# A change to a kernel

A Trainium2 kernel in raw Bass. Each change is traced through the code before it is run; then its result is given, and at the end why.

## The inputs

The reference program's inputs, by name, type and shape:

~~~text
x: float32 [16, 256, 320]
ctx_2048: float32 [16, 256, 512]
fside_S_0: float32 [256]
L0_xattn_Wq: float32 [320, 320]
L0_xattn_Wk: float32 [512, 320]
L0_xattn_Wv: float32 [512, 320]
L0_xattn_Wk_ip: float32 [512, 320]
L0_xattn_Wv_ip: float32 [512, 320]
L0_xattn_Wout: float32 [320, 320]
L0_xattn_bout: float32 [320]
L1_xattn_W_q: float32 [320, 320]
L1_xattn_W_k: float32 [512, 320]
L1_xattn_W_v: float32 [512, 320]
L1_xattn_W_k_ip: float32 [512, 320]
L1_xattn_W_v_ip: float32 [512, 320]
L1_xattn_W_out: float32 [320, 320]
L1_xattn_b_out: float32 [320]
~~~

## The kernel

This version passes the check below. Parts that the changes do not touch are left out, as marked.

~~~python
from contextlib import ExitStack
import concourse.bass as bass
from concourse import mybir
F32 = mybir.dt.float32
BF16 = mybir.dt.bfloat16
ALU = mybir.AluOpType
ACT = mybir.ActivationFunctionType
AX = mybir.AxisListType
B, S, C, CD, H, D = 16, 256, 320, 512, 20, 16
T = 256
HG = 4
SLOT = 32
CC = [(0, 107), (107, 107), (214, 106)]
MT = [(0, 128), (128, 128), (256, 64)]
KC = CD // 128
Q_PARTS = (0, 0, 0, 1, 1, 2)
K_PARTS = (0, 1, 2, 0, 1, 0)
KQ = 16 * len(Q_PARTS)
NATK = KQ
TRK = KQ + 4
LEAD = 11
SCALE = float(D) ** -0.5
EPS = 1e-12
class Plan:
    ENGINES = ("sync", "gpsimd", "scalar", "vector", "tensor")
    def __init__(self, per):
        self.ops = {e: [] for e in self.ENGINES}
        self.count, self.at, self.seen = {}, {}, {e: {} for e in self.ENGINES}
        self.period, self.per = -1, per
        self.starts = {}
    def start(self, period):
        self.period = period
        self.starts[period] = dict(self.count)
    def op(self, eng, fn, need=(), done=None, step=1):
        waits = []
        for label in need:
            if label is None:
                continue
            if label not in self.at:
                idx = label[1][0] if isinstance(label[1], tuple) else label[1]
                assert idx < 0, label
                continue
            kind, value = self.at[label]
            if self.seen[eng].get(kind, 0) < value:
                self.seen[eng][kind] = value
                waits.append((kind, value))
        if done is not None:
            kind, idx = done
            self.count[kind] = self.count.get(kind, 0) + step
            self.at[done] = (kind, self.count[kind])
            self.at[(kind.rstrip("01"), idx)] = (kind, self.count[kind])
            done = kind
        self.ops[eng].append((self.period, tuple(waits), fn, done, step))
    def same(self, p, q, grow):
        for e in self.ENGINES:
            a = [o for o in self.ops[e] if o[0] == p]
            b = [o for o in self.ops[e] if o[0] == q]
            if len(a) != len(b):
                return False
            for x, y in zip(a, b):
                if x[3] != y[3] or [w[0] for w in x[1]] != [w[0] for w in y[1]]:
                    return False
                if any(v + (q - p) * grow.get(k, 0) != w for (k, v), (_, w) in zip(x[1], y[1])):
                    return False
        return True
    def emit(self, nc, ctx):
        last = max(self.starts)
        first = None
        for f in range(1, last):
            grow = {k: self.starts[f + 1].get(k, 0) - self.starts[f].get(k, 0) for k in self.count}
            ends = [p for p in range(f + 1, last) if all(self.same(f, q, grow) for q in range(f + 1, p + 1))]
            if ends:
                first, end = f, ends[-1]
                break
        assert first is not None and end - first >= 4, (first, last)
        sems = {k: ctx.enter_context(nc.semaphore("s_" + k)) for k in self.count}
        block = ctx.enter_context(nc.Block())
        def run(eng, period, i):
            for p, waits, fn, done, step in self.ops[eng[0]]:
                if p != period:
                    continue
                for k, v in waits:
                    eng[1].wait_ge(sems[k], v if i is None else v + i * grow[k])
                ins = fn(eng[1], (lambda b: b) if i is None else (lambda b: b + i * self.per))
                if done is not None:
                    ins.then_inc(sems[done], step)
        def program(name, e):
            for p in range(-1, first):
                run((name, e), p, None)
            if any(o[0] == first for o in self.ops[name]):
                with e.Fori(0, end - first + 1) as i:
                    run((name, e), first, i)
            for p in range(end + 1, last + 2):
                run((name, e), p, None)
        @block.sync
        def _(e):
            program("sync", e)
            for k, v in self.count.items():
                if k.startswith("store"):
                    e.wait_ge(sems[k], v)
        @block.gpsimd
        def _(e):
            program("gpsimd", e)
        @block.scalar
        def _(e):
            program("scalar", e)
        @block.vector
        def _(e):
            program("vector", e)
        @block.tensor
        def _(e):
            program("tensor", e)
def xattn_layer(nc, ctx, first_layer, x_nat, x_t, ctx_t, mask, wq, wk, wv, wki, wvi, wout, bias,
                ident_h, sel_h, kmask_h, vmask_h, parts_h, y_nat, y_t):
    NT = 77 if first_layer else T - 4
    NI = T - NT
    L0 = first_layer
    def sb(name, shape, dt=F32):
        return ctx.enter_context(nc.sbuf_tensor(name + ("_0" if L0 else "_1"), shape, dt))
    def bank(name):
        return ctx.enter_context(nc.psum_tensor(name + ("_0" if L0 else "_1"), [128, 512], F32))
    WQ = sb("WQ", [128, 3, C])
    WO = sb("WO", [128, 3, C])
    WK, WKI, WV, WVI = (sb(n, [128, KC, C]) for n in ("WK", "WKI", "WV", "WVI"))
    BIAS = sb("BIAS", [128, C])
    IDENT = sb("IDENT", [128, 128])
    MASK = sb("MASK", [128, 2])
    XT = sb("XT", [128, 2, 3, S])
    CT = sb("CT", [128, 2, KC, T])
    XN = sb("XN", [128, 2, 2, C])
    QKF = sb("QKF", [128, 3, 2 * S])
    RES = sb("RES", [128, 2 * S])
    PARTS = sb("PARTS", [128, 3, 3, 2 * S], BF16)
    QS = sb("QS", [TRK, 2, H, S], BF16)
    KS = sb("KS", [TRK, 2, H, T], BF16)
    MX = sb("MX", [128, 2, 2, 8])
    NH = sb("NH", [8, 2, 2, S], BF16)
    NP = 8
    P = sb("P", [128, NP, 2 * S])
    PVS = sb("PVS", [128, 2 * S])
    ON = sb("ON", [128, 2, 2, 2, H * SLOT])
    HS = sb("HS", [128, 2, C])
    HT = sb("HT", [128, 3, S])
    Y = sb("Y", [128, 2, C])
    XB = sb("XB", [128, 2, C])
    R1 = sb("R1", [128, 2, 2, H])
    VB = sb("VB", [128, 2, 2, H, SLOT])
    if L0:
        VA = sb("VA", [NT, 2, H, SLOT])
        CZ = sb("CZ", [128, KC, 128])
        IPONE = sb("IPONE", [128, H])
        G0 = sb("G0", [NT, T])
        TPM = sb("TPM", [128, 4, 2])
        TP = sb("TP", [128, 2, NT])
        TPN = sb("TPN", [128, 2, NT])
        TPT = sb("TPT", [NT, S])
        SN = sb("SN", [128, 2, 2, NI])
        ST = sb("ST", [128, 2, 2 * S])
        TMP = sb("TMP", [128, 2, 2, NI])
        TA = sb("TA", [128, 2, 2 * S])
        YT = sb("YT", [128, 3, S])
    else:
        GL = sb("GL", [128, 2, 3, 128])
        E21 = sb("E21", [128, SLOT])
        ONES = sb("ONES", [128, 128])
        ZP = sb("ZP", [128, NP, 2 * S])
        SQ = sb("SQ", [128, KC, 4])
        CIP = sb("CIP", [128, KC, 80])
        RN = sb("RN", [128, 3, 4])
        RNI = sb("RNI", [128, 2, 4])
        KMASK = sb("KMASK", [128, 8, 4])
        KBD = sb("KBD", [128, 3, 8, 4])
        VMASK = sb("VMASK", [80, C])
        VIP = sb("VIP", [80, 2, C])
        SC = sb("SC", [128, 2, 2, 80])
        HALF = sb("HALF", [128, 2, H])
        NRM = sb("NRM", [128, 4, 2, H])
        FU = sb("FU", [128, 6, 2, 80])
        FM = sb("FM", [128, 4, 2, H])
        PT = sb("PT", [80, S])
    NAT = [bank(f"NAT{k}") for k in range(2)]
    TR = [bank(f"TR{k}") for k in range(2)]
    PV = bank("PV")
    n_misc = 3 if L0 else 2
    MISC = [bank(f"MISC{k}") for k in range(n_misc)]
    if not L0:
        GP = bank("GP")
    pl = Plan(2)
    op = pl.op
    qk_bank = {}
    misc_state = {"n": 0, "last": [None] * n_misc}
    def misc():
        k = misc_state["n"] % n_misc
        misc_state["n"] += 1
        return k, misc_state["last"][k]
    def free_after(k, label):
        misc_state["last"][k] = label
    def setup():
        n_w = 0
        def load(dst, src):
            op("sync", lambda e, bx: e.dma_start(dst, src), done=("w", 0), step=16)
        for c, (c0, cn) in enumerate(CC):
            load(WQ[0:cn, c, :], wq[c0:c0 + cn, :])
            load(WO[0:cn, c, :], wout[c0:c0 + cn, :])
        for w_sb, w_dr in ((WK, wk), (WKI, wki), (WV, wv), (WVI, wvi)):
            load(w_sb[:, :, :], w_dr.rearrange("(k p) n -> p k n", p=128))
        load(BIAS[:, :], bias)
        load(IDENT[:, :], ident_h)
        load(MASK[:, :], mask)
        for par in range(2):
            load(KS[KQ:TRK, par, :, :], sel_h)
        if not L0:
            load(KMASK[:, :, :], kmask_h)
            load(VMASK[:, :], vmask_h)
        ms = lambda ap, v: op("vector", lambda e, bx: e.memset(ap, v), done=("init", 0))
        ms(QS[KQ:TRK, :, :, :], 0.0)
        ms(VB[:, :, :, :, :], 0.0)
        if L0:
            ms(VA[:, :, :, :], 0.0)
            op("vector", lambda e, bx: e.memset(VA[:, :, :, D:D + 1], 1.0), need=[("init", 0)], done=("init", 0))
            ms(G0[:, :], 0.0)
            ms(CZ[:, :, :], 0.0)
            load(IPONE[:, :], vmask_h)
            op("vector", lambda e, bx: e.tensor_copy(VB[:, :, 0, :, D], IPONE[:, :].unsqueeze(1).broadcast_to([128, 2, H])),
               need=[("w", 0), ("init", 0)], done=("init", 0))
            op("vector", lambda e, bx: e.memset(VB[:, :, 1, :, D:D + 1], 1.0), need=[("init", 0)], done=("init", 0))
        else:
            ms(KS[0:KQ, :, :, NT:T], 0.0)
            ms(GL[:, :, :, :], 0.0)
            ms(E21[:, :], 0.0)
            ms(ONES[:, :], 1.0)
            ms(HALF[:, :, :], 0.5)
            ms(KBD[:, :, :, :], 0.0)
            op("vector", lambda e, bx: e.memset(E21[:, 21:22], 1.0), need=[("init", 0)], done=("init", 0))
            op("vector", lambda e, bx: e.memset(VB[:, :, 0, :, D:D + 1], 1.0), done=("init", 0))
            op("vector", lambda e, bx: e.memset(VB[0:NT - 128, :, 1, :, D:D + 1], 1.0), done=("init", 0))
        op("tensor", lambda e, bx: e.transpose(MISC[0][:, 0:128], IDENT[:, :], IDENT[:, :]),
           need=[("w", 0), ("init", 0)], done=("warm", 0))
    READY = [("w", 0), ("init", 0)]
    def loads(b):
        p = b % 2
        for c, (c0, cn) in enumerate(CC):
            op("sync", lambda e, bx, c=c, c0=c0, cn=cn: e.dma_start(XT[0:cn, p, c, :], x_t[bx(b), c0:c0 + cn, :]),
               need=[("qk", (b - 2, 2))], done=(f"ld{p}", b), step=16)
        op("sync", lambda e, bx: e.dma_start(CT[:, p, :, :], ctx_t[bx(b)].rearrange("(k q) t -> q k t", q=128)),
           need=[("ctlast", b - 2), ("ctpool", b - 2)], done=(f"ld{p}", b), step=16)
    def load_residual(b):
        p = b % 2
        op("sync", lambda e, bx: e.dma_start(XN[:, p, :, :], x_nat[bx(b)].rearrange("(a q) c -> q a c", q=128)),
           need=[("xb", b - 2)], done=(f"xn{p}", b), step=16)
    def group(out, pairs, need, done=None):
        for n, (lhs, rhs) in enumerate(pairs):
            op("tensor", lambda e, bx, n=n, lhs=lhs, rhs=rhs: e.matmul(
                out, lhs, rhs, start=(n == 0), stop=(n == len(pairs) - 1)),
               need=need if n == 0 else (), done=done if n == len(pairs) - 1 else None)
    def project_q(b, m):
        p, (m0, mn) = b % 2, MT[m]
        qk_bank[m], last = misc()
        group(MISC[qk_bank[m]][0:mn, 0:S], [(WQ[0:cn, c, m0:m0 + mn], XT[0:cn, p, c, :]) for c, (_, cn) in enumerate(CC)],
              READY + [("ld", b), last])
        free_after(qk_bank[m], ("qkh", (b, m)))
    def project_k(b, m):
        p, (m0, mn), k = b % 2, MT[m], qk_bank[m]
        group(MISC[k][0:mn, S:S + NT], [(WK[:, c, m0:m0 + mn], CT[:, p, c, 0:NT]) for c in range(KC)], ())
        group(MISC[k][0:mn, S + NT:S + T], [(WKI[:, c, m0:m0 + mn], CT[:, p, c, NT:T]) for c in range(KC)], (),
              ("qk", (b, m)))
        op("scalar", lambda e, bx: e.copy(QKF[0:mn, m, :], MISC[k][0:mn, :]),
           need=[("qk", (b, m)), ("parts", (b - 1, m)), ("qkfread", b - 1)], done=("qkf", (b, m)))
        op("scalar", lambda e, bx: e.copy(PARTS[0:mn, m, 0, :], MISC[k][0:mn, :]),
           need=[("spill", b - 1)], done=("qkh", (b, m)))
        op("gpsimd", lambda e, bx: e.tensor_tensor(RES[0:mn, :], QKF[0:mn, m, :], PARTS[0:mn, m, 0, :], ALU.subtract),
           need=[("qkh", (b, m)), ("parts", (b, m - 1) if m else (b - 1, 2))], done=("split", (b, m)))
    def split_rest(b, m):
        mn = MT[m][1]
        op("scalar", lambda e, bx: e.copy(PARTS[0:mn, m, 1, :], RES[0:mn, :]), need=[("split", (b, m))], done=("split2", (b, m)))
        op("gpsimd", lambda e, bx: e.tensor_tensor(PARTS[0:mn, m, 2, :], RES[0:mn, :], PARTS[0:mn, m, 1, :], ALU.subtract),
           need=[("split2", (b, m))], done=("parts", (b, m)))
    def spill_parts(b):
        p = b % 2
        for m, (m0, mn) in enumerate(MT):
            for qk in range(2):
                op("sync", lambda e, bx, m=m, m0=m0, mn=mn, qk=qk: e.dma_start(
                    parts_h[p, qk, :, m0:m0 + mn, :].rearrange("j r t -> r j t"),
                    PARTS[0:mn, m, :, qk * S:(qk + 1) * S]),
                   need=[("parts", (b, m)), ("stack", b - 2)], done=("spill", b), step=16)
    def stack_parts(b):
        p = b % 2
        for r in range(len(Q_PARTS)):
            for qk, dst, parts, n in ((0, QS, Q_PARTS, S), (1, KS, K_PARTS, T if L0 else NT)):
                op("sync", lambda e, bx, r=r, qk=qk, dst=dst, parts=parts, n=n: e.dma_start(
                    dst[16 * r:16 * r + 16, p, :, 0:n],
                    parts_h[p, qk, parts[r], :, 0:n].rearrange("(h d) t -> d h t", d=D)),
                   need=[("spill", b), ("trans", 20 * (b - 2) + 19)] + READY, done=(f"stack{p}", b), step=16)
    def project_v(b, which):
        p = b % 2
        k, last = misc()
        tag = ("vmm", (b, which))
        need = READY + [("ld", b), last] + ([("cz", b)] if L0 else [])
# ... lines 299 to 310 left out
        src = MISC[k][0:n, 0:C].rearrange("p (h d) -> p h d", d=D)
# ... lines 312 to 316 left out
    def clear_text(b):
        op("gpsimd", lambda e, bx: e.tensor_copy(CZ[:, :, NT:128], CT[:, b % 2, :, NT:128]),
           need=READY + [("ld", b), ("ctlast", b - 1)], done=("cz", b))
        pl.at[("ctpool", b)] = pl.at[("cz", b)]
# ... lines 321 to 342 left out
    def gram_text_ip(b):
        k, last = misc()
        group(MISC[k][0:NT, 0:NI], [(CT[:, b % 2, c, 0:NT], CT[:, b % 2, c, NT:T]) for c in range(KC)],
              READY + [("ld", b), last], ("g0", b))
        op("scalar", lambda e, bx: e.mul(G0[:, NT:T], MISC[k][0:NT, 0:NI], 0.5),
           need=[("g0", b), ("stmm", b - 1)] + READY, done=("g0s", b))
        free_after(k, ("g0s", b))
    def probs_t(b):
        k, last = misc()
        for a in range(2):
            op("tensor", lambda e, bx, a=a: e.transpose(MISC[k][0:NT, a * 128:(a + 1) * 128], TPN[:, a, :], IDENT[:, :]),
               need=[("tpn", b), last], done=("tpt", b))
        op("scalar", lambda e, bx: e.copy(TPT[:, :], MISC[k][0:NT, 0:S]), need=[("tpt", b), ("stmm", b - 1)], done=("tpts", b))
        free_after(k, ("tpts", b))
    def sem_natural(b):
        k, last = misc()
        for a in range(2):
            group(MISC[k][:, a * NI:(a + 1) * NI], [(TPT[:, a * 128:(a + 1) * 128], G0[:, NT:T])],
                  [("tpts", b), ("g0s", b), last], ("snmm", b))
        op("scalar", lambda e, bx: e.copy(SN[:, b % 2, :, :], MISC[k][:, 0:2 * NI].rearrange("p (a t) -> p a t", a=2)),
           need=[("snmm", b), ("max", 20 * (b - 2) + 19)], done=("sn", b))
        free_after(k, ("sn", b))
    def sem_transposed(b):
        k, last = misc()
        for a in range(2):
            group(MISC[k][:, a * S:(a + 1) * S], [(G0[:, a * 128:(a + 1) * 128], TPT[:, :])], [last], ("stmm", b))
        op("scalar", lambda e, bx: e.copy(ST[:, b % 2, :], MISC[k][:, :]),
           need=[("stmm", b), ("sadd", 20 * (b - 2) + 19)], done=("st", b))
        free_after(k, ("st", b))
    def gram(b, which):
        p = b % 2
        k, last = misc()
        need = READY + [("ld", b), last]
        if which == 0:
            group(MISC[k][:, 0:128], [(CT[:, p, c, 0:128], CT[:, p, c, 0:128]) for c in range(KC)], need)
            group(MISC[k][:, 128:132], [(CT[:, p, c, 0:128], CT[:, p, c, NT:T]) for c in range(KC)], (), ("gr", (b, 0)))
            jobs = [(GL[:, p, 0, :], MISC[k][:, 0:128], 1.0)]
            n, c0, tt = 128, 128, 0
        else:
            n, c0, tt = NT - 128, NT, 1
            group(MISC[k][0:n, 0:T], [(CT[:, p, c, 128:NT], CT[:, p, c, :]) for c in range(KC)], need, ("gr", (b, 1)))
            jobs = [(GL[0:n, p, 1, :], MISC[k][0:n, 0:128], 2.0), (GL[0:n, p, 2, 0:n], MISC[k][0:n, 128:NT], 1.0)]
        for dst, src, f in jobs:
            op("scalar", lambda e, bx, dst=dst, src=src, f=f: e.mul(dst, src, f),
               need=[("gr", (b, which)), ("gpmm", 20 * (b - 2) + 19)] + READY, done=("gl", b))
        op("scalar", lambda e, bx: e.copy(VB[0:n, p, tt, :, D + 1:D + 5],
                                          MISC[k][0:n, c0:c0 + 4].unsqueeze(1).broadcast_to([n, H, 4])),
           need=[("pv", (b - 2, 4))], done=("gl", b))
        pl.at[("gl", (b, which))] = pl.at[("gl", b)]
        free_after(k, ("gl", (b, which)))
    def ip_copies(b):
        p = b % 2
        ipc = CT[:, p, :, NT:T]
        op("gpsimd", lambda e, bx: e.tensor_tensor(SQ[:, :, :], ipc, ipc, ALU.mult),
           need=READY + [("ld", b), ("rnmm", b - 1)], done=("cip", b))
        op("gpsimd", lambda e, bx: e.tensor_copy(CIP[:, :, :].rearrange("p k (h n) -> p k h n", n=4),
                                                 ipc.unsqueeze(2).broadcast_to([128, KC, H, 4])),
           need=[("vipmm", b - 1)], done=("cip", b))
        pl.at[("ctpool", b)] = pl.at[("cip", b)]
    def ip_values(b):
        k, last = misc()
        group(MISC[k][0:80, 0:C], [(CIP[:, c, :], WVI[:, c, :]) for c in range(KC)], [("cip", b), last], ("vipmm", b))
        op("vector", lambda e, bx: e.tensor_tensor(VIP[:, b % 2, :], MISC[k][0:80, 0:C], VMASK[:, :], ALU.mult),
           need=READY + [("vipmm", b), ("ipmm", (b - 2, 1))], done=("vip", b))
        free_after(k, ("vip", b))
    def ip_norms(b):
        k, last = misc()
        group(MISC[k][:, 0:4], [(ONES[:, :], SQ[:, c, :]) for c in range(KC)], [("cip", b), last], ("rnmm", b))
        op("vector", lambda e, bx: e.tensor_copy(RN[:, 0, :], MISC[k][:, 0:4]), need=[("rnmm", b), ("rn", (b - 1, 1))], done=("rn", (b, 0)))
        free_after(k, ("rn", (b, 0)))
        op("gpsimd", lambda e, bx: e.tensor_tensor(RN[:, 1, :], RN[:, 0, :], HALF[:, 0, 0:4], ALU.pow),
           need=READY + [("rn", (b, 0)), ("rn", (b - 1, 2))], done=("rn1", b))
        op("vector", lambda e, bx: e.tensor_scalar(RN[:, 2, :], RN[:, 1, :], EPS, None, ALU.max),
           need=[("rn1", b), ("rn", (b - 1, 2))], done=("rn", (b, 1)))
        op("vector", lambda e, bx: e.reciprocal(RNI[:, b % 2, :], RN[:, 2, :]), need=[("rn", (b, 1)), ("fu", (b - 2, 0))], done=("rn", (b, 2)))
    def ip_scores(b):
        op("vector", lambda e, bx: e.tensor_tensor(
            KBD[:, 0:2, :, :], KMASK[:, :, :].unsqueeze(1).broadcast_to([128, 2, 8, 4]),
            QKF[:, 0:2, S + NT:S + T].unsqueeze(2).broadcast_to([128, 2, 8, 4]), ALU.mult),
           need=READY + [("qkf", (b, 2)), ("scmm", b - 1)], done=("kbd", b))
        op("vector", lambda e, bx: e.tensor_tensor(
            KBD[0:64, 2, :, :], KMASK[0:64, :, :], QKF[0:64, 2, S + NT:S + T].unsqueeze(1).broadcast_to([64, 8, 4]),
            ALU.mult), done=("kbd", b))
        k, last = misc()
        for a in range(2):
            for m, (_, mn) in enumerate(MT):
                w = mn // 4
                group(MISC[k][:, a * 80 + m * 32:a * 80 + m * 32 + w],
                      [(QKF[0:mn, m, a * 128:(a + 1) * 128], KBD[0:mn, m, 0:w // 4, :])],
                      [("kbd", b), last], ("scmm", b))
        pl.at[("qkfread", b)] = pl.at[("scmm", b)]
        op("vector", lambda e, bx: e.tensor_scalar(SC[:, b % 2, :, :], MISC[k][:, 0:160].rearrange("p (a n) -> p a n", a=2),
                                                   SCALE, None, ALU.mult),
           need=[("scmm", b), ("fu", (b - 2, 1))], done=("sc", b))
        free_after(k, ("sc", b))
    def maxima(s):
        b, h = divmod(s, H)
        p, k, gp, j = b % 2, s % 2, (s // HG) % 2, h % HG
        for a in range(2):
            op("tensor", lambda e, bx, a=a: e.matmul(
                NAT[k][:, a * T:(a + 1) * T], QS[0:NATK, p, h, a * 128:(a + 1) * 128], KS[0:NATK, p, h, :],
                start=True, stop=True),
               need=READY + [("stack", b), ("max", s - 2)], done=("nat", s))
        v = NAT[k][:, :].rearrange("p (a t) -> p a t", a=2)
        if L0:
            op("vector", lambda e, bx: e.tensor_tensor(TMP[:, k, :, :], v[:, :, NT:T], SN[:, p, :, :], ALU.add),
               need=[("nat", s), ("sn", b), ("max", s - 2)], done=("nadd", s))
        op("vector", lambda e, bx: e.tensor_reduce(MX[:, gp, :, j], v[:, :, 0:NT], AX.X, ALU.max, negate=True),
           need=[("nat", s), ("mxt", s // HG - 2)], done=None if L0 else ("max", s))
        if L0:
            op("vector", lambda e, bx: e.tensor_reduce(MX[:, gp, :, HG + j], TMP[:, k, :, :], AX.X, ALU.max, negate=True),
               need=[("nadd", s)], done=("max", s))
    def max_rows(g):
        b, hg = divmod(g, H // HG)
        gp, p = g % 2, b % 2
        w = 8 if L0 else 4
        k, last = misc()
        for a in range(2):
            op("tensor", lambda e, bx, a=a: e.transpose(MISC[k][0:w, a * 128:(a + 1) * 128], MX[:, gp, a, 0:w], IDENT[:, :]),
               need=[("max", HG * g + HG - 1), last], done=("mxt", g))
        op("vector", lambda e, bx: e.tensor_copy(NH[0:w, gp, 0, :], MISC[k][0:w, 0:S]),
           need=[("mxt", g), ("mrow", g - 2)], done=("nh", g))
        op("vector", lambda e, bx: e.tensor_tensor(NH[0:w, gp, 1, :], MISC[k][0:w, 0:S], NH[0:w, gp, 0, :], ALU.subtract),
           need=[("nh", g)], done=("nm", g))
        free_after(k, ("nm", g))
        for part in range(2):
            for grp in range(w // HG):
                r = KQ + 2 * part + grp
                op("sync", lambda e, bx, part=part, grp=grp, r=r: e.dma_start(
                    QS[r:r + 1, p, HG * hg:HG * hg + HG, :], NH[HG * grp:HG * grp + HG, gp, part, :]),
                   need=READY + [("nm", g), ("trans", HG * (g - 10) + 3)], done=(f"mrow{gp}", g), step=16)
    def exponentials(s):
        b, h = divmod(s, H)
        p, k = b % 2, s % 2
        for a in range(2):
            op("tensor", lambda e, bx, a=a: e.matmul(
                TR[k][:, a * S:(a + 1) * S], KS[0:TRK, p, h, a * 128:(a + 1) * 128], QS[0:TRK, p, h, :],
                start=True, stop=True),
               need=READY + [("stack", b), ("mrow", s // HG), ("sadd" if L0 else "exp", s - 2)], done=("trans", s))
        if L0:
            op("vector", lambda e, bx: e.tensor_tensor(TA[:, k, :], TR[k][:, :], ST[:, p, :], ALU.add),
               need=[("trans", s), ("st", b), ("exp", s - 2)], done=("sadd", s))
        op("scalar", lambda e, bx: e.activation(P[:, s % NP, :], TA[:, k, :] if L0 else TR[k][:, :], ACT.Exp, scale=SCALE),
           need=[("sadd" if L0 else "trans", s), ("pv", divmod((s - NP) // HG, H // HG))],
           done=("exp", s))
    def quadratic(s):
        b, h = divmod(s, H)
        p, r = b % 2, s % NP
        n2 = NT - 128
        p0, p1 = P[:, r, 0:S], P[0:n2, r, S:2 * S]
        group(GP[:, 0:S], [(GL[:, p, 0, :], p0), (GL[0:n2, p, 1, :], p1)], [("exp", s), ("gl", b), ("zp", s - 1)])
        group(GP[:, S:2 * S], [(GL[0:n2, p, 2, :], p1)], (), ("gpmm", s))
        op("vector", lambda e, bx: e.tensor_tensor(ZP[:, r, :], GP[:, :], P[:, r, :], ALU.mult),
           need=[("gpmm", s), ("pv", divmod((s - NP) // HG, H // HG))], done=("zp", s))
    def weighted_sums(g):
        b, hg = divmod(g, H // HG)
        p = b % 2
        lab = ("pv", (b, hg))
        need = [("exp", HG * g + HG - 1), ("v", b), ("pvs", g - 1)]
        rounds = []
        if L0:
            rounds.append([(PV[SLOT * j:SLOT * (j + 1), 0:S], VA[:, p, HG * hg + j, :], P[0:NT, (HG * g + j) % NP, 0:S], True, True)
                           for j in range(HG)])
            for tt in range(2):
                rounds.append([(PV[SLOT * j:SLOT * (j + 1), S:2 * S], VB[:, p, tt, HG * hg + j, :],
                                P[:, (HG * g + j) % NP, tt * S:(tt + 1) * S], tt == 0, tt == 1) for j in range(HG)])
        else:
            need.append(("gl", b))
            need.append(("zp", HG * g + HG - 1))
            for tt in range(2):
                rounds.append([(PV[SLOT * j:SLOT * (j + 1), 0:S], VB[:, p, tt, HG * hg + j, :],
                                P[:, (HG * g + j) % NP, tt * S:(tt + 1) * S], tt == 0, False) for j in range(HG)])
            for tt in range(2):
                rounds.append([(PV[SLOT * j:SLOT * (j + 1), 0:S], E21[:, :],
                                ZP[:, (HG * g + j) % NP, tt * S:(tt + 1) * S], False, tt == 1) for j in range(HG)])
        flat = [x for r in rounds for x in r]
        for n, (out, lhs, rhs, st, sp) in enumerate(flat):
            op("tensor", lambda e, bx, out=out, lhs=lhs, rhs=rhs, st=st, sp=sp: e.matmul(out, lhs, rhs, start=st, stop=sp),
               need=need if n == 0 else (), done=lab if n == len(flat) - 1 else None)
        w = 2 * S if L0 else S
        op("scalar", lambda e, bx: e.copy(PVS[:, 0:w], PV[:, 0:w]), need=[lab, ("ont", g - 1)], done=("pvs", g))
    def to_natural(g):
        b, hg = divmod(g, H // HG)
        k, last = misc()
        n = 4 if L0 else 2
        for a in range(n):
            op("tensor", lambda e, bx, a=a: e.transpose(MISC[k][:, a * 128:(a + 1) * 128], PVS[:, a * 128:(a + 1) * 128], IDENT[:, :]),
               need=[("pvs", g), last], done=("ont", g))
        op("scalar", lambda e, bx: e.copy(
            ON[:, b % 2, 0:n // 2, :, 128 * hg:128 * (hg + 1)],
            MISC[k][:, 0:n * 128].rearrange("p (v a n) -> p v a n", v=n // 2, a=2)),
           need=[("ont", g), ("hs", b - 2)], done=("on", g))
        free_after(k, ("on", g))
    def on_view(b, v):
        return ON[:, b % 2, v, :, :].rearrange("p a (h s) -> p a h s", s=SLOT)
    def residual(b):
        op("gpsimd", lambda e, bx: e.tensor_tensor(XB[:, :, :], XN[:, b % 2, :, :],
                                                   BIAS[:, :].unsqueeze(1).broadcast_to([128, 2, C]), ALU.add),
           need=READY + [("xn", b), ("y", (b - 1, 1))], done=("xb", b))
    HSV = HS[:, :, :].rearrange("p a (h d) -> p a h d", d=D)
    def combine_l0(b):
        A_, B_ = on_view(b, 0), on_view(b, 1)
        g = 5 * b + 4
        op("vector", lambda e, bx: e.reciprocal(R1[:, 0, :, :], A_[:, :, :, D]), need=[("on", g), ("hs", b - 1)], done=("cmb", (b, 0)))
        op("vector", lambda e, bx: e.reciprocal(R1[:, 1, :, :], B_[:, :, :, D]), done=("cmb", (b, 1)))
        for a in range(2):
            op("vector", lambda e, bx, a=a: e.tensor_scalar(R1[:, 1, a, :], R1[:, 1, a, :], MASK[:, a:a + 1], None, ALU.mult),
               need=READY + [("cmb", (b, 1))], done=("cmb", (b, 2)))
        bc = lambda v: R1[:, v, :, :].unsqueeze(3).broadcast_to([128, 2, H, D])
        for v, X in enumerate((A_, B_)):
            op("vector", lambda e, bx, v=v, X=X: e.tensor_tensor(X[:, :, :, 0:D], X[:, :, :, 0:D], bc(v), ALU.mult),
               need=[("cmb", (b, 2))], done=("cmb", (b, 3)))
        op("vector", lambda e, bx: e.tensor_tensor(HSV, A_[:, :, :, 0:D], B_[:, :, :, 0:D], ALU.add),
           need=[("cmb", (b, 3)), ("hst", (b - 1, 1))], done=("hs", b))
    def combine_l1(b, stage):
        A_ = on_view(b, 0)
        g = 5 * b + 4
        V = lambda fn, need=(), done=None: op("vector", fn, need=need, done=done) if stage == now[0] else None
        q = b % 2
        now = [0]
        rz = R1[:, 0, :, :]
        V(lambda e, bx: e.reciprocal(rz, A_[:, :, :, D]), [("on", g), ("hs", b - 1), ("fu", (b - 1, 0))], ("cmb", (b, 0)))
        V(lambda e, bx: e.tensor_scalar(NRM[:, 0, :, :], A_[:, :, :, D + 5], 0.0, None, ALU.max), [("nrm", b - 1)], ("cmb", (b, 1)))
        if stage == 0:
          op("gpsimd", lambda e, bx: e.tensor_tensor(NRM[:, 1, :, :], NRM[:, 0, :, :], HALF[:, :, :], ALU.pow),
           need=READY + [("cmb", (b, 1)), ("cmb", (b - 1, 2))], done=("nrm", b))
        now[0] = 1
        V(lambda e, bx: e.tensor_tensor(NRM[:, 2, :, :], NRM[:, 1, :, :], rz, ALU.mult), [("nrm", b), ("cmb", (b - 1, 3))], ("cmb", (b, 2)))
        V(lambda e, bx: e.tensor_scalar(NRM[:, 2, :, :], NRM[:, 2, :, :], EPS, None, ALU.max), [("cmb", (b, 2))], ("cmb", (b, 3)))
        V(lambda e, bx: e.reciprocal(NRM[:, 3, :, :], NRM[:, 2, :, :]), [("cmb", (b, 3)), ("cmb", (b - 1, 5))], ("cmb", (b, 4)))
        V(lambda e, bx: e.scalar_tensor_tensor(NRM[:, 3, :, :], NRM[:, 3, :, :], 0.5, rz, ALU.mult, ALU.mult), [("cmb", (b, 4))], ("cmb", (b, 5)))
        F = lambda i: FU[:, i, :, :].rearrange("p a (h n) -> p a h n", n=4)
        V(lambda e, bx: e.tensor_tensor(F(0), A_[:, :, :, D + 1:D + 5], NRM[:, 3, :, :].unsqueeze(3).broadcast_to([128, 2, H, 4]), ALU.mult),
          [("cmb", (b, 5)), ("fu", (b - 1, 0))], ("f1", b))
        V(lambda e, bx: e.tensor_tensor(FU[:, 1, :, :].rearrange("p a (h n) -> p (a h) n", n=4),
                                        FU[:, 0, :, :].rearrange("p a (h n) -> p (a h) n", n=4),
                                        RNI[:, q, :].unsqueeze(1).broadcast_to([128, 2 * H, 4]), ALU.mult),
          [("f1", b), ("rn", (b, 2)), ("fu", (b - 1, 1))], ("fu", (b, 0)))
        V(lambda e, bx: e.tensor_tensor(FU[:, 2, :, :], FU[:, 1, :, :], SC[:, q, :, :], ALU.add), [("fu", (b, 0)), ("sc", b), ("fu", (b - 1, 2))], ("fu", (b, 1)))
        V(lambda e, bx: e.tensor_reduce(FM[:, 0, :, :], F(2), AX.X, ALU.max), [("fu", (b, 1)), ("fu", (b - 1, 2))], ("f2", b))
        V(lambda e, bx: e.tensor_tensor(F(3), F(2), FM[:, 0, :, :].unsqueeze(3).broadcast_to([128, 2, H, 4]), ALU.subtract),
          [("f2", b), ("fexp", b - 1)], ("fu", (b, 2)))
        if stage == 1:
          op("scalar", lambda e, bx: e.activation(FU[:, 4, :, :], FU[:, 3, :, :], ACT.Exp), need=[("fu", (b, 2)), ("fu", (b - 1, 4))], done=("fexp", b))
        now[0] = 2
        V(lambda e, bx: e.tensor_reduce(FM[:, 1, :, :], F(4), AX.X, ALU.add), [("fexp", b), ("fu", (b - 1, 3))], ("f3", b))
        V(lambda e, bx: e.reciprocal(FM[:, 2, :, :], FM[:, 1, :, :]), [("f3", b), ("fu", (b - 1, 3))], ("f4", b))
        for a in range(2):
            V(lambda e, bx, a=a: e.tensor_scalar(FM[:, 3, a, :], FM[:, 2, a, :], MASK[:, a:a + 1], None, ALU.mult),
              READY + [("f4", b), ("fu", (b - 1, 4))], ("fu", (b, 3)))
        V(lambda e, bx: e.tensor_tensor(F(5), F(4), FM[:, 3, :, :].unsqueeze(3).broadcast_to([128, 2, H, 4]), ALU.mult),
          [("fu", (b, 3)), ("ptt", b - 1)], ("fu", (b, 4)))
        V(lambda e, bx: e.tensor_tensor(HSV, A_[:, :, :, 0:D], rz.unsqueeze(3).broadcast_to([128, 2, H, D]), ALU.mult),
          [("hst", (b - 1, 1))], ("tx", b))
    def ip_probs_t(b):
        k, last = misc()
        for a in range(2):
            op("tensor", lambda e, bx, a=a: e.transpose(MISC[k][0:80, a * 128:(a + 1) * 128], FU[:, 5, a, :], IDENT[:, :]),
               need=[("fu", (b, 4)), last], done=("ptt", b))
        op("scalar", lambda e, bx: e.copy(PT[:, :], MISC[k][0:80, 0:S]), need=[("ptt", b), ("ipmm", (b - 1, 1))], done=("pt", b))
        free_after(k, ("pt", b))
    def ip_out(b, a):
        k, last = misc()
        group(MISC[k][:, 0:C], [(PT[:, a * 128:(a + 1) * 128], VIP[:, b % 2, :])], [("pt", b), ("vip", b), last], ("ipmm", (b, a)))
        op("vector", lambda e, bx: e.tensor_tensor(HS[:, a, :], HS[:, a, :], MISC[k][:, 0:C], ALU.add),
           need=[("ipmm", (b, a)), ("tx", b)], done=("hs", b))
        pl.at[("hsa", (b, a))] = pl.at[("hs", b)]
        free_after(k, ("hsa", (b, a)))
    def hs_t(b, a):
        k, last = misc()
        for c, (c0, cn) in enumerate(CC):
            op("tensor", lambda e, bx, c=c, c0=c0, cn=cn: e.transpose(MISC[k][0:cn, c * 128:(c + 1) * 128], HS[:, a, c0:c0 + cn], IDENT[:, :]),
               need=[("hs", b), last], done=("hst", (b, a)))
        src = MISC[k][0:106, 0:384].rearrange("p (c q) -> p c q", c=3)
        op("scalar", lambda e, bx: e.copy(HT[0:106, :, a * 128:(a + 1) * 128], src),
           need=[("hst", (b, a)), ("omm", (b - 1, 1))], done=("ht", (b, a)))
        op("scalar", lambda e, bx: e.copy(HT[96:107, 0:2, a * 128:(a + 1) * 128],
                                          MISC[k][96:107, 0:256].rearrange("p (c q) -> p c q", c=2)),
           need=[("ht", (b, a))], done=("ht2", (b, a)))
        free_after(k, ("ht2", (b, a)))
    def project_out(b, a):
        k, last = misc()
        group(MISC[k][:, 0:C], [(HT[0:cn, c, a * 128:(a + 1) * 128], WO[0:cn, c, :]) for c, (_, cn) in enumerate(CC)],
              [("ht2", (b, a)), last], ("omm", (b, a)))
        op("vector", lambda e, bx: e.tensor_tensor(Y[:, a, :], MISC[k][:, 0:C], XB[:, a, :], ALU.add),
           need=[("omm", (b, a)), ("xb", b), ("store", b - 1)] + ([("ytt", (b - 1, 1))] if L0 else []), done=("y", (b, a)))
        free_after(k, ("y", (b, a)))
        if a == 1:
            op("sync", lambda e, bx: e.dma_start(y_nat[bx(b)].rearrange("(a q) c -> q a c", q=128), Y[:, :, :]),
               need=[("y", (b, 1))], done=("store", b), step=16)
    def y_transposed(b, a):
        k, last = misc()
        for c, (c0, cn) in enumerate(CC):
# ... lines 636 to 647 left out
    def at(slot, fn, *args):
        agenda.setdefault(slot, []).append((fn, args))
    for b in range(B):
        base = H * (b - 1)
# ... lines 652 to 657 left out
        at(base + 3, stack_parts, b)
        if L0:
            at(base, clear_text, b)
            at(base + 2, text_logits, b)
# ... lines 662 to 665 left out
            at(base + 7, sem_transposed, b)
            at(base + 8, project_v, b, 1)
            at(base + 10, project_v, b, 2)
        else:
            at(base, ip_copies, b)
            at(base + 2, gram, b, 0)
            at(base + 3, gram, b, 1)
            at(base + 4, project_v, b, 0)
            at(base + 6, project_v, b, 1)
            at(base + 7, ip_norms, b)
            at(base + 8, ip_scores, b)
            at(base + 13, ip_values, b)
        base = H * b
        for s in range(base, base + H):
            at(s - LEAD, maxima, s)
            at(s, exponentials, s)
            if not L0:
                at(s + 1, quadratic, s)
        for hg in range(H // HG):
            g = b * (H // HG) + hg
            at(HG * g + HG - LEAD + 1, max_rows, g)
            at(HG * g + HG + 1, weighted_sums, g)
            at(HG * g + HG + 3, to_natural, g)
        base += H
        at(base - 4, load_residual, b)
        at(base + 2, residual, b)
        if L0:
            at(base + 5, combine_l0, b)
            at(base + 9, hs_t, b, 0)
            at(base + 11, hs_t, b, 1)
            at(base + 12, project_out, b, 0)
            at(base + 13, project_out, b, 1)
            at(base + 14, y_transposed, b, 0)
            at(base + 15, y_transposed, b, 1)
        else:
            at(base + 4, combine_l1, b, 0)
            at(base + 6, combine_l1, b, 1)
            at(base + 8, combine_l1, b, 2)
            at(base + 10, ip_probs_t, b)
            at(base + 11, ip_out, b, 0)
            at(base + 12, ip_out, b, 1)
            at(base + 13, hs_t, b, 0)
            at(base + 14, hs_t, b, 1)
            at(base + 15, project_out, b, 0)
            at(base + 16, project_out, b, 1)
    setup()
    rank = {maxima: 0, max_rows: 1, exponentials: 2, quadratic: 3, weighted_sums: 4, to_natural: 5}
    for slot in sorted(agenda):
        if slot >= 0 and slot % (2 * H) == 0:
            pl.start(slot // (2 * H))
        for fn, args in sorted(agenda[slot], key=lambda x: rank.get(x[0], 6)):
            fn(*args)
    pl.emit(nc, ctx)
def build(nc, a, out):
    x1 = nc.dram_tensor("x1", (B, S, C), F32, kind="Internal").ap()
    x1_t = nc.dram_tensor("x1_t", (B, C, S), F32, kind="Internal").ap()
    parts = nc.dram_tensor("qk_parts", (2, 2, 3, C, S), BF16, kind="Internal").ap()
    with ExitStack() as ctx:
        xattn_layer(nc, ctx, True, a["x"], a["x_t"], a["ctx_t"], a["mask"],
                    a["L0_xattn_Wq"], a["L0_xattn_Wk"], a["L0_xattn_Wv"], a["L0_xattn_Wk_ip"], a["L0_xattn_Wv_ip"],
                    a["L0_xattn_Wout"], a["bias0"], a["ident"], a["sel0"], None, a["ip_rows"], parts, x1, x1_t)
    with ExitStack() as ctx:
        xattn_layer(nc, ctx, False, x1, x1_t, a["ctx_t"], a["mask"],
                    a["L1_xattn_W_q"], a["L1_xattn_W_k"], a["L1_xattn_W_v"], a["L1_xattn_W_k_ip"], a["L1_xattn_W_v_ip"],
                    a["L1_xattn_W_out"], a["bias1"], a["ident"], a["sel1"], a["kmask"], a["vmask"], parts, out, None)
def kernel(**inputs):
    import numpy as np
# ... lines 733 to 755 left out
    for name, v in arr.items():
        arrays[f"in_{name}"] = v
        args[name] = nc.dram_tensor(f"in_{name}", v.shape, mybir.dt.from_np(v.dtype), kind="ExternalInput").ap()
    out = nc.dram_tensor("out_0", (B, S, C), F32, kind="ExternalOutput").ap()
# ... lines 760 to 763 left out
~~~

## The check

Each version is built for the chip and then run in the instruction-level simulator with its race detector on. The run must end, and the outputs must be finite and agree with the reference within bounds. A version can fail by a data race, a semaphore race, a deadlock, NaN or inf, wrong values, a read of memory that it has not written, or a refusal by the build. The simulator fills memory that was never written with NaN and refuses most reads of bytes that still belong to an earlier tile.

## Change 1, to the kernel above

~~~diff
--- before.py
+++ after.py
@@ -2,6 +2,7 @@
 import concourse.bass as bass
 from concourse import mybir
 F32 = mybir.dt.float32
+F32R = mybir.dt.float32r
 BF16 = mybir.dt.bfloat16
 ALU = mybir.AluOpType
 ACT = mybir.ActivationFunctionType
@@ -138,7 +139,7 @@
     NP = 8
     P = sb("P", [128, NP, 2 * S])
     PVS = sb("PVS", [128, 2 * S])
-    ON = sb("ON", [128, 2, 2, 2, H * SLOT])
+    ON = sb("ON", [128, 2, 2 if L0 else 1, 2, H * SLOT])
     HS = sb("HS", [128, 2, C])
     HT = sb("HT", [128, 3, S])
     Y = sb("Y", [128, 2, C])
@@ -160,10 +161,15 @@
         TA = sb("TA", [128, 2, 2 * S])
         YT = sb("YT", [128, 3, S])
     else:
-        GL = sb("GL", [128, 2, 3, 128])
+        GH = sb("GH", [128, 2, 3, 128], F32R)
+        GL = sb("GL", [128, 2, 3, 128], F32R)
+        NS = 3
+        PH = sb("PH", [128, NS, 2 * S], F32R)
+        PL = sb("PL", [128, NS, 2 * S], F32R)
         E21 = sb("E21", [128, SLOT])
         ONES = sb("ONES", [128, 128])
-        ZP = sb("ZP", [128, NP, 2 * S])
+        ZP = sb("ZP", [128, NS, 2 * S])
+        ZS = sb("ZS", [128, NP, S])
         SQ = sb("SQ", [128, KC, 4])
         CIP = sb("CIP", [128, KC, 80])
         RN = sb("RN", [128, 3, 4])
@@ -226,7 +232,8 @@
             op("vector", lambda e, bx: e.memset(VB[:, :, 1, :, D:D + 1], 1.0), need=[("init", 0)], done=("init", 0))
         else:
             ms(KS[0:KQ, :, :, NT:T], 0.0)
-            ms(GL[:, :, :, :], 0.0)
+            ms(GH[:, :, :, :].bitcast(F32), 0.0)
+            ms(GL[:, :, :, :].bitcast(F32), 0.0)
             ms(E21[:, :], 0.0)
             ms(ONES[:, :], 1.0)
             ms(HALF[:, :, :], 0.5)
@@ -376,18 +383,22 @@
         if which == 0:
             group(MISC[k][:, 0:128], [(CT[:, p, c, 0:128], CT[:, p, c, 0:128]) for c in range(KC)], need)
             group(MISC[k][:, 128:132], [(CT[:, p, c, 0:128], CT[:, p, c, NT:T]) for c in range(KC)], (), ("gr", (b, 0)))
-            jobs = [(GL[:, p, 0, :], MISC[k][:, 0:128], 1.0)]
+            jobs = [(GH[:, p, 0, :], GL[:, p, 0, :], MISC[k][:, 0:128], 1.0)]
             n, c0, tt = 128, 128, 0
         else:
             n, c0, tt = NT - 128, NT, 1
             group(MISC[k][0:n, 0:T], [(CT[:, p, c, 128:NT], CT[:, p, c, :]) for c in range(KC)], need, ("gr", (b, 1)))
-            jobs = [(GL[0:n, p, 1, :], MISC[k][0:n, 0:128], 2.0), (GL[0:n, p, 2, 0:n], MISC[k][0:n, 128:NT], 1.0)]
-        for dst, src, f in jobs:
-            op("scalar", lambda e, bx, dst=dst, src=src, f=f: e.mul(dst, src, f),
-               need=[("gr", (b, which)), ("gpmm", 20 * (b - 2) + 19)] + READY, done=("gl", b))
+            jobs = [(GH[0:n, p, 1, :], GL[0:n, p, 1, :], MISC[k][0:n, 0:128], 2.0),
+                    (GH[0:n, p, 2, 0:n], GL[0:n, p, 2, 0:n], MISC[k][0:n, 128:NT], 1.0)]
         op("scalar", lambda e, bx: e.copy(VB[0:n, p, tt, :, D + 1:D + 5],
                                           MISC[k][0:n, c0:c0 + 4].unsqueeze(1).broadcast_to([n, H, 4])),
-           need=[("pv", (b - 2, 4))], done=("gl", b))
+           need=[("gr", (b, which)), ("pv", (b - 2, 4))] + READY, done=("vc", b))
+        for hi, lo, src, f in jobs:
+            op("scalar", lambda e, bx, hi=hi, src=src, f=f: e.mul(hi, src, f),
+               need=[("gpmm", 20 * (b - 2) + 19)], done=("gh", b))
+        for hi, lo, src, f in jobs:
+            op("vector", lambda e, bx, hi=hi, lo=lo, src=src, f=f: e.scalar_tensor_tensor(
+                lo, src, f, hi.bitcast(F32), ALU.mult, ALU.subtract), need=[("gh", b)], done=("gl", b))
         pl.at[("gl", (b, which))] = pl.at[("gl", b)]
         free_after(k, ("gl", (b, which)))
     def ip_copies(b):
@@ -444,14 +455,14 @@
                 start=True, stop=True),
                need=READY + [("stack", b), ("max", s - 2)], done=("nat", s))
         v = NAT[k][:, :].rearrange("p (a t) -> p a t", a=2)
+        op("vector", lambda e, bx: e.tensor_reduce(MX[:, gp, :, j], v[:, :, 0:NT], AX.X, ALU.max),
+           need=[("nat", s), ("mxt", s // HG - 2)] + ([("sn", b), ("max", s - 2)] if L0 else []),
+           done=None if L0 else ("max", s))
         if L0:
-            op("vector", lambda e, bx: e.tensor_tensor(TMP[:, k, :, :], v[:, :, NT:T], SN[:, p, :, :], ALU.add),
-               need=[("nat", s), ("sn", b), ("max", s - 2)], done=("nadd", s))
-        op("vector", lambda e, bx: e.tensor_reduce(MX[:, gp, :, j], v[:, :, 0:NT], AX.X, ALU.max, negate=True),
-           need=[("nat", s), ("mxt", s // HG - 2)], done=None if L0 else ("max", s))
-        if L0:
-            op("vector", lambda e, bx: e.tensor_reduce(MX[:, gp, :, HG + j], TMP[:, k, :, :], AX.X, ALU.max, negate=True),
-               need=[("nadd", s)], done=("max", s))
+            for a in range(2):
+                op("vector", lambda e, bx, a=a: e.tensor_tensor_reduce(
+                    TMP[:, k, a, :], v[:, a, NT:T], SN[:, p, a, :], 1.0, -3.0e38, ALU.add, ALU.max,
+                    MX[:, gp, a, HG + j:HG + j + 1]), done=("max", s))
     def max_rows(g):
         b, hg = divmod(g, H // HG)
         gp, p = g % 2, b % 2
@@ -460,9 +471,10 @@
         for a in range(2):
             op("tensor", lambda e, bx, a=a: e.transpose(MISC[k][0:w, a * 128:(a + 1) * 128], MX[:, gp, a, 0:w], IDENT[:, :]),
                need=[("max", HG * g + HG - 1), last], done=("mxt", g))
-        op("vector", lambda e, bx: e.tensor_copy(NH[0:w, gp, 0, :], MISC[k][0:w, 0:S]),
+        op("scalar", lambda e, bx: e.mul(NH[0:w, gp, 0, :], MISC[k][0:w, 0:S], -1.0),
            need=[("mxt", g), ("mrow", g - 2)], done=("nh", g))
-        op("vector", lambda e, bx: e.tensor_tensor(NH[0:w, gp, 1, :], MISC[k][0:w, 0:S], NH[0:w, gp, 0, :], ALU.subtract),
+        op("vector", lambda e, bx: e.scalar_tensor_tensor(NH[0:w, gp, 1, :], MISC[k][0:w, 0:S], -1.0, NH[0:w, gp, 0, :],
+                                                              ALU.mult, ALU.subtract),
            need=[("nh", g)], done=("nm", g))
         free_after(k, ("nm", g))
         for part in range(2):
@@ -485,15 +497,22 @@
         op("scalar", lambda e, bx: e.activation(P[:, s % NP, :], TA[:, k, :] if L0 else TR[k][:, :], ACT.Exp, scale=SCALE),
            need=[("sadd" if L0 else "trans", s), ("pv", divmod((s - NP) // HG, H // HG))],
            done=("exp", s))
+    def split_exponentials(s):
+        r, k = s % NP, s % NS
+        op("scalar", lambda e, bx: e.copy(PH[:, k, :], P[:, r, :]), need=[("exp", s), ("gpmm", s - NS)], done=("ph", s))
+        op("gpsimd", lambda e, bx: e.tensor_tensor(PL[:, k, :], P[:, r, :], PH[:, k, :].bitcast(F32), ALU.subtract),
+           need=[("ph", s)], done=("pl", s))
     def quadratic(s):
         b, h = divmod(s, H)
-        p, r = b % 2, s % NP
+        p, r, k = b % 2, s % NP, s % NS
         n2 = NT - 128
-        p0, p1 = P[:, r, 0:S], P[0:n2, r, S:2 * S]
-        group(GP[:, 0:S], [(GL[:, p, 0, :], p0), (GL[0:n2, p, 1, :], p1)], [("exp", s), ("gl", b), ("zp", s - 1)])
-        group(GP[:, S:2 * S], [(GL[0:n2, p, 2, :], p1)], (), ("gpmm", s))
-        op("vector", lambda e, bx: e.tensor_tensor(ZP[:, r, :], GP[:, :], P[:, r, :], ALU.mult),
-           need=[("gpmm", s), ("pv", divmod((s - NP) // HG, H // HG))], done=("zp", s))
+        three = lambda n, g, c0: [(X[0:n, p, g, :], Z[0:n, k, c0:c0 + S]) for X, Z in ((GH, PH), (GL, PH), (GH, PL))]
+        group(GP[:, 0:S], three(128, 0, 0) + three(n2, 1, S), [("pl", s), ("gl", b), ("zp", s - 1)])
+        group(GP[:, S:2 * S], three(n2, 2, S), (), ("gpmm", s))
+        op("vector", lambda e, bx: e.tensor_tensor(ZP[:, k, :], GP[:, :], P[:, r, :], ALU.mult),
+           need=[("gpmm", s), ("zs", s - NS)], done=("zp", s))
+        op("gpsimd", lambda e, bx: e.tensor_tensor(ZS[:, r, :], ZP[:, k, 0:S], ZP[:, k, S:2 * S], ALU.add),
+           need=[("zp", s), ("pv", divmod((s - NP) // HG, H // HG))], done=("zs", s))
     def weighted_sums(g):
         b, hg = divmod(g, H // HG)
         p = b % 2
@@ -507,14 +526,13 @@
                 rounds.append([(PV[SLOT * j:SLOT * (j + 1), S:2 * S], VB[:, p, tt, HG * hg + j, :],
                                 P[:, (HG * g + j) % NP, tt * S:(tt + 1) * S], tt == 0, tt == 1) for j in range(HG)])
         else:
-            need.append(("gl", b))
-            need.append(("zp", HG * g + HG - 1))
+            need.append(("vc", b))
+            need.append(("zs", HG * g + HG - 1))
             for tt in range(2):
                 rounds.append([(PV[SLOT * j:SLOT * (j + 1), 0:S], VB[:, p, tt, HG * hg + j, :],
                                 P[:, (HG * g + j) % NP, tt * S:(tt + 1) * S], tt == 0, False) for j in range(HG)])
-            for tt in range(2):
-                rounds.append([(PV[SLOT * j:SLOT * (j + 1), 0:S], E21[:, :],
-                                ZP[:, (HG * g + j) % NP, tt * S:(tt + 1) * S], False, tt == 1) for j in range(HG)])
+            rounds.append([(PV[SLOT * j:SLOT * (j + 1), 0:S], E21[:, :], ZS[:, (HG * g + j) % NP, :], False, True)
+                           for j in range(HG)])
         flat = [x for r in rounds for x in r]
         for n, (out, lhs, rhs, st, sp) in enumerate(flat):
             op("tensor", lambda e, bx, out=out, lhs=lhs, rhs=rhs, st=st, sp=sp: e.matmul(out, lhs, rhs, start=st, stop=sp),
@@ -550,9 +568,9 @@
                need=READY + [("cmb", (b, 1))], done=("cmb", (b, 2)))
         bc = lambda v: R1[:, v, :, :].unsqueeze(3).broadcast_to([128, 2, H, D])
         for v, X in enumerate((A_, B_)):
-            op("vector", lambda e, bx, v=v, X=X: e.tensor_tensor(X[:, :, :, 0:D], X[:, :, :, 0:D], bc(v), ALU.mult),
+            op("gpsimd", lambda e, bx, v=v, X=X: e.tensor_tensor(X[:, :, :, 0:D], X[:, :, :, 0:D], bc(v), ALU.mult),
                need=[("cmb", (b, 2))], done=("cmb", (b, 3)))
-        op("vector", lambda e, bx: e.tensor_tensor(HSV, A_[:, :, :, 0:D], B_[:, :, :, 0:D], ALU.add),
+        op("gpsimd", lambda e, bx: e.tensor_tensor(HSV, A_[:, :, :, 0:D], B_[:, :, :, 0:D], ALU.add),
            need=[("cmb", (b, 3)), ("hst", (b - 1, 1))], done=("hs", b))
     def combine_l1(b, stage):
         A_ = on_view(b, 0)
@@ -672,20 +690,21 @@
             at(base + 3, gram, b, 1)
             at(base + 4, project_v, b, 0)
             at(base + 6, project_v, b, 1)
-            at(base + 7, ip_norms, b)
-            at(base + 8, ip_scores, b)
-            at(base + 13, ip_values, b)
+            at(base + 8, ip_norms, b)
+            at(base + 9, ip_scores, b)
+            at(base + 14, ip_values, b)
         base = H * b
         for s in range(base, base + H):
             at(s - LEAD, maxima, s)
             at(s, exponentials, s)
             if not L0:
-                at(s + 1, quadratic, s)
+                at(s, split_exponentials, s)
+                at(s + 2, quadratic, s)
         for hg in range(H // HG):
             g = b * (H // HG) + hg
             at(HG * g + HG - LEAD + 1, max_rows, g)
-            at(HG * g + HG + 1, weighted_sums, g)
-            at(HG * g + HG + 3, to_natural, g)
+            at(HG * g + HG + (1 if L0 else 2), weighted_sums, g)
+            at(HG * g + HG + (3 if L0 else 4), to_natural, g)
         base += H
         at(base - 4, load_residual, b)
         at(base + 2, residual, b)
@@ -698,18 +717,18 @@
             at(base + 14, y_transposed, b, 0)
             at(base + 15, y_transposed, b, 1)
         else:
-            at(base + 4, combine_l1, b, 0)
-            at(base + 6, combine_l1, b, 1)
-            at(base + 8, combine_l1, b, 2)
-            at(base + 10, ip_probs_t, b)
-            at(base + 11, ip_out, b, 0)
-            at(base + 12, ip_out, b, 1)
-            at(base + 13, hs_t, b, 0)
-            at(base + 14, hs_t, b, 1)
-            at(base + 15, project_out, b, 0)
-            at(base + 16, project_out, b, 1)
+            at(base + 5, combine_l1, b, 0)
+            at(base + 7, combine_l1, b, 1)
+            at(base + 9, combine_l1, b, 2)
+            at(base + 11, ip_probs_t, b)
+            at(base + 12, ip_out, b, 0)
+            at(base + 13, ip_out, b, 1)
+            at(base + 14, hs_t, b, 0)
+            at(base + 15, hs_t, b, 1)
+            at(base + 16, project_out, b, 0)
+            at(base + 17, project_out, b, 1)
     setup()
-    rank = {maxima: 0, max_rows: 1, exponentials: 2, quadratic: 3, weighted_sums: 4, to_natural: 5}
+    rank = {maxima: 0, max_rows: 1, exponentials: 2, split_exponentials: 2, quadratic: 3, weighted_sums: 4, to_natural: 5}
     for slot in sorted(agenda):
         if slot >= 0 and slot % (2 * H) == 0:
             pl.start(slot // (2 * H))
~~~

### Trace

**Step 1, inventory.**
- `F32R` is a new name. `ON` in layer 1 shrinks its third dimension to 1.
- Layer 1 gains `GH`, `PH`, `PL` and `ZS`. `GL` becomes F32R, `ZP` drops to `NS = 3` slots, and `GH`/`GL` are zeroed through bitcasts.
- `gram`: scalar writes VB (`vc`), then the high parts (`gh`). Vector writes the low parts (`gl`).
- `maxima`: the plain reduce comes first and is no longer negated. Layer 0 uses two `tensor_tensor_reduce` ops, each incrementing `max`.
- `max_rows`: the sign is applied here, with `nh` now on scalar.
- `split_exponentials` is new (`ph`, `pl`). `quadratic` runs three products, then ZP (`zp`) and ZS (`zs`), with slot `s % NS`.
- `weighted_sums` waits on `vc` and `zs`, and has one E21 round.
- `combine_l0`: three ops move to gpsimd. Layer 1 agenda slots shift by one.

**Step 2, space in layer 1.** Shared tensors: 159,944 bytes per partition with ON at 10,240. Layer 1 tensors: GH+GL 6,144, PH+PL 12,288, ZP 6,144, ZS 8,192, the rest 14,000, together 46,768. The total is 206,712, against about 208 KiB (212,992) usable by the Trainium skill's SBUF page. It fits. `on_view(b, 0)` and the `0:n // 2 = 0:1` write stay inside the smaller ON.

**Step 3, `gram`.** Does vector read the bank beside scalar? The vector ops wait on the last `gh`, which scalar issues after the VB copy on a FIFO queue. The overwrite of GL is covered too: `gh` waits on `gpmm` of `20 * (b - 2) + 19`, and vector waits on `gh`. `free_after` names the final `gl`. No hole appears here.

**Step 4, `maxima` and `max_rows`.** In layer 0 the first reduce carries the waits for `nat`, `mxt`, `sn` and `max` of s-2, and the two following vector ops come after it in order. `max` grows by 2 per head, and the label records the second increment. Only one input is in PSUM. Sign: NH0 = bf16(-m), NH1 = -m - NH0, as before. The vector op on NH part 1 does not wait on `mrow` directly, but `nh` comes from a scalar op that waited on `mrow` of g-2. Closed by that chain.

**Step 5, `combine_l0`.** `cmb` is now incremented by two engines. Batch 0: vector takes it to 2, then 4; gpsimd waits for 4, takes it to 6, waits for 6 and raises `hs`. Vector's next `cmb` increment waits on `hs` of b-1, so the increments cannot mix. ON is rewritten only after `hs` of b-2. The partitions match in and out, so each Q7 core reads its own data.

**Step 6, operand rules.** PH, GH, PL and GL are each written as F32R by scalar, gpsimd or vector, and gpsimd reads only SBUF. The zero memsets go through an F32 view. The Trainium skill does not say more about producers of float32r operands, so a small doubt remains.

**Step 7, is the rotation of three compatible with the emitted loop?** `emit` finds a repeating period and emits `run((name, e), first, i)` inside `Fori(0, end - first + 1)`. The closures are those of period `first`. Only `bx` and the wait values depend on `i`, so `PH[:, k, :]` keeps the k of period `first`. A period is `2 * H = 40` slots. Old moduli: 40 % 8 = 0 and 40 % 2 = 0. New one: 40 % 3 = 1. Does `same` reject this? It compares `x[3]`, wait kinds and wait values, never the function. The waits `gpmm` of s-3 and `zs` of s-3 grow steadily, so it accepts. The assertion demands at least five looped periods.

**Step 8, by hand.** Take `first` = 1, so heads 40 to 79 are split in trip 0: head 77 uses slot 2, head 78 slot 0, head 79 slot 1. Unrolled, head 80 would use slot 2. In trip 1 the head-80 code is the head-40 code, with slot 40 % 3 = 1, which is head 79's slot.
- Scalar writes `PH[:, 1, :]` for head 80 after waiting on `exp` 80 and `gpmm` 77.
- Gpsimd reads `PH[:, 1, :]` for head 79 in `PL = P - PH`, signalling `pl` 79.

Does anything order that read before the write? `gpmm` 77 implies `pl` 77 only. `exp` 80 comes through `trans` 80, whose tensor position precedes quadratic 78 (slot 80, rank 4 after rank 2). So no `pl` 79 is implied, and the `pv` label for s-8 is older still. The read and write are unordered.

**Step 9, the other users.** Quadratic of head 78 runs in trip 1 with head 38's code, slot 38 % 3 = 2. Slot 2 holds head 77, while head 78 went to slot 0. So wrong data is multiplied as well. Its ZP write goes to slot 2, also used by head 77. Vector waits on `zs` 75 and `gpmm` 78. `gpmm` 78 implies `pl` 78 and, by its own wait, `zp` 77. On gpsimd `pl` 78 and even `pl` 79 are issued before the ZS add of head 77. That add may therefore still be reading `ZP[:, 2, :]`: a second unordered pair. A different `first` only renames the slots, since the mismatch is 40 % 3.

**Step 10, other waits.** E21 accumulation now uses `False, True` once, after VB rounds that start the group. `vc` and `zs` are issued before `weighted_sums` at slot 4g+6, since quadratic of head 4g+3 is at 4g+5 with lower rank. Every wait names an earlier op in the trace, so no cycle is seen.

**Step 11, weighing.** Layer 0 looks sound. In layer 1 every loop back-edge leaves PH and ZP accesses without an order, and two heads per period also get the wrong operands. The race detector should meet the unordered accesses before any final comparison. Wrong values rank second, and a build refusal over float32r a distant third. The forecast is a data race at the first back-edge of layer 1's loop.

Verdict before the run: it fails with a data race (chance of passing: 4 in 100).

### Result

The version failed with a data race.

~~~text
RaceCondition: Single-core race (core 0)
WRITE(ZP_1) without proper synchronization with prior op READ(ZP_1) which is Pool instruction #392, but this WRITE is only synchronized with Pool instructions through #388.
Prior Instruction I-6655 :  PL TensorTensor wait:S[s_zp]>=R[Pool_tmp_6628] out=[dt.float32@ZS_1_set+1280:[[2048, 128], [1, 256]]] in=[dt.float32@ZP_1_set+1024:[[1536, 128], [1, 256]], dt.float32@ZP_1_set+1280:[[1536, 128], [1, 256]]] op=AluOpType.add  update:S[s_zs]++1
Current Instruction I-8625 : DVE TensorTensor wait:S[s_zs]>=R[DVE_tmp_8622] out=[dt.float32@ZP_1_set+1024:[[1536, 128], [1, 512]]] in=[dt.float32@GP_1_set:[[512, 128], [1, 512]], dt.float32@P_1_set+3072:[[4096, 128], [1, 512]]] op=AluOpType.mult  update:S[s_zp]++1
~~~

## Trying a fix

Step 9 found it. `ZP_1` at +1024 is slot 2; prior `ZS_1`+1280 is head 77, current `P_1`+3072 head 78 under head 38's code. Slots must divide 40: four for `PH`/`PL`, and two for `ZP` behind `zs` of s-2, since four everywhere, 212,856 bytes, leaves practically nothing of the about 208 KiB.

~~~diff
--- before.py
+++ after.py
@@ -164,10 +164,10 @@
         GH = sb("GH", [128, 2, 3, 128], F32R)
         GL = sb("GL", [128, 2, 3, 128], F32R)
-        NS = 3
+        NS = 4
         PH = sb("PH", [128, NS, 2 * S], F32R)
         PL = sb("PL", [128, NS, 2 * S], F32R)
         E21 = sb("E21", [128, SLOT])
         ONES = sb("ONES", [128, 128])
-        ZP = sb("ZP", [128, NS, 2 * S])
+        ZP = sb("ZP", [128, 2, 2 * S])
         ZS = sb("ZS", [128, NP, S])
         SQ = sb("SQ", [128, KC, 4])
@@ -510,7 +510,7 @@
         group(GP[:, 0:S], three(128, 0, 0) + three(n2, 1, S), [("pl", s), ("gl", b), ("zp", s - 1)])
         group(GP[:, S:2 * S], three(n2, 2, S), (), ("gpmm", s))
-        op("vector", lambda e, bx: e.tensor_tensor(ZP[:, k, :], GP[:, :], P[:, r, :], ALU.mult),
-           need=[("gpmm", s), ("zs", s - NS)], done=("zp", s))
-        op("gpsimd", lambda e, bx: e.tensor_tensor(ZS[:, r, :], ZP[:, k, 0:S], ZP[:, k, S:2 * S], ALU.add),
+        op("vector", lambda e, bx: e.tensor_tensor(ZP[:, s % 2, :], GP[:, :], P[:, r, :], ALU.mult),
+           need=[("gpmm", s), ("zs", s - 2)], done=("zp", s))
+        op("gpsimd", lambda e, bx: e.tensor_tensor(ZS[:, r, :], ZP[:, s % 2, 0:S], ZP[:, s % 2, S:2 * S], ALU.add),
            need=[("zp", s), ("pv", divmod((s - NP) // HG, H // HG))], done=("zs", s))
     def weighted_sums(g):
~~~

Both 40 % 4 and 40 % 2 are 0, so each trip of the loop continues the slots of the last one. `gpmm` of s-4 frees `PH` and `PL`, and `zs` of s-2 frees `ZP`; both labels are traced earlier, so no cycle arises. Space becomes 206,712 + 4,096 - 2,048 = 208,760 bytes, under about 208 KiB. What remains is a second fault that the race hid, such as values from the float32r split outside the bounds. A pass is likely. Chance of passing: 88 in 100.

The patched version passed the check.

The run confirms that rotations of four and two slots fit the emitted loop and that layer 1 fits in SBUF; the patched version was not run on a chip. The patch cures the fault. It gives up one `ZP` slot, so vector may be two heads ahead of the `ZS` add rather than three, and it adds 2,048 bytes. The `PH`/`PL` and `ZP` hunks were not tested apart.

## Why change 1 failed

The emitted loop freezes slot numbers. `emit` repeats the closures of period `first`, and only `bx` and the wait values follow the trip, so a rotation that steps once per head is safe there when its depth divides the 40 heads of a period. `same` compares semaphore kinds and values, not slots. Before the change ZP used `s % NP`, and 40 % 8 = 0. A chip would be harmed as well: the ZP overwrite is unordered between two engines, and quadratic for head 78 reads PH slot 2 while its data lies in slot 0.

The trace in hindsight. The forecast was right, for the right cause. Steps 7 and 9 decided it; the PH pair of step 8 is not the one reported, and that no other wait on the scalar queue orders it rests in part on agenda lines that are left out. Recounted and correct: 206,712 bytes, heads 40 to 79, and the slots of heads 77 to 80.

Step 1 is false in "Layer 1 agenda slots shift by one": `gram` stays at `base + 2` and `base + 3`, and `project_v`, `ip_copies` and `exponentials` stay too. The same step's "with slot `s % NS`" does not hold for `ZS`, which `quadratic` writes at `r`, that is `s % NP`. Step 8 gives quadratic "rank 4"; the printed `rank` has `quadratic: 3` and `weighted_sums: 4`. Three still comes after rank 2, so its conclusion holds.

Step 6's float32r doubt is settled for the build and the simulator by the pass of the patched version. That run also showed no cycle of waits, as step 10 expected.

To carry over. When a buffer's rotation depth changes in a kernel whose emitter replays one unrolled period as a loop, check that the number of steps the rotation takes in one period (here 40 heads) divides by the new depth. A check that compares only waits does not see the slots.
